# Move the V-window spreading DMAs of the transformer phase from the SP queue to the ACT queue, and adjust the ordering of the XV rearrangement

A Trainium2 kernel in raw Bass, reviewed for correctness before it was run.

## The reference

~~~python
import numpy as np
import jax
import jax.numpy as jnp
def _softmax(x, axis=-1):
    return jax.nn.softmax(x, axis=axis)
def _gelu(x):
    return jax.nn.gelu(x, approximate=True)
def _silu(x):
    return jax.nn.silu(x)
def _sigmoid(x):
    return jax.nn.sigmoid(x)
def _layernorm(x, axis=-1, eps=1e-05):
    m = jnp.mean(x, axis=axis, keepdims=True)
    v = jnp.var(x, axis=axis, keepdims=True)
    return (x - m) / jnp.sqrt(v + eps)
def _scatter_add(tgt, idx, src, axis=0):
    return tgt.at[idx].add(src)
def _segment_sum(src, seg, n):
    return jax.ops.segment_sum(src, seg, n)
kernel_name = 'mk_recurrent_d1_jaxref_r8_9fa15f'
def setup_inputs(seed: int=0):
    np.random.seed(seed)
    _w = jnp.asarray
    def _L0_attn_setup():
        import jax, jax.numpy as jnp
        import numpy as np
        DM, EXP, N, K, FRAC = (128, 2, 16, 4, 16)
        D = DM * EXP
        DTR = D // FRAC
        EPS = 1e-06
        def _mamba_block(x, rms_w, in_W, in_b, conv_w, conv_b, A_log, dbc_W, dbc_b, dup_W, dup_b, out_W, out_b):
            residual = x
            h = x * jax.lax.rsqrt(jnp.mean(x * x, axis=-1, keepdims=True) + EPS) * rms_w
            proj = h @ in_W + in_b
            x1, g = (proj[..., :D], proj[..., D:])
            xt = jnp.transpose(x1, (0, 2, 1))
            xc = jax.lax.conv_general_dilated(xt, conv_w[:, None, :], window_strides=(1,), padding=[(K - 1, 0)], feature_group_count=D, dimension_numbers=('NCH', 'OIH', 'NCH'))
            xc = xc + conv_b[:, None]
            x1 = jax.nn.silu(jnp.transpose(xc, (0, 2, 1)))
            A = -jnp.exp(A_log)
            dbc = x1 @ dbc_W + dbc_b
            delta, Bm, Cm = (dbc[..., :DTR], dbc[..., DTR:DTR + N], dbc[..., DTR + N:])
            delta = jax.nn.softplus(delta @ dup_W + dup_b)
            A_disc = jnp.exp(delta[..., None] * A)
            B_x = delta[..., None] * Bm[:, :, None, :] * x1[..., None]
            Ad_t = jnp.transpose(A_disc, (1, 0, 2, 3))
            Bx_t = jnp.transpose(B_x, (1, 0, 2, 3))
            def step(hc, inp):
                a, b = inp
                hc = a * hc + b
                return (hc, hc)
            h0 = jnp.zeros((x.shape[0], D, N), x1.dtype)
            _, hs = jax.lax.scan(step, h0, (Ad_t, Bx_t))
            y = jnp.einsum('tbdn,btn->btd', hs, Cm)
            y = jax.nn.silu(g) * y
            out = y @ out_W + out_b
            return out + residual
        key = jax.random.key(seed)
        ks = jax.random.split(key, 12)
        s = lambda fan: 1.0 / np.sqrt(fan)
        x = jax.random.normal(ks[0], (2, 128, DM), jnp.float32)
        rms_w = jnp.ones((DM,), jnp.float32)
        in_W = jax.random.normal(ks[1], (DM, 2 * D), jnp.float32) * s(DM)
        in_b = jax.random.normal(ks[2], (2 * D,), jnp.float32) * s(DM)
        conv_w = jax.random.normal(ks[3], (D, K), jnp.float32) * s(K)
        conv_b = jax.random.normal(ks[4], (D,), jnp.float32) * s(K)
        A_log = jnp.log(jnp.tile(jnp.arange(1, N + 1, dtype=jnp.float32), (D, 1)))
        dbc_W = jax.random.normal(ks[5], (D, DTR + 2 * N), jnp.float32) * s(D)
        dbc_b = jax.random.normal(ks[6], (DTR + 2 * N,), jnp.float32) * s(D)
        dup_W = jax.random.normal(ks[7], (DTR, D), jnp.float32) * s(DTR)
        dup_b = jax.random.normal(ks[8], (D,), jnp.float32) * s(DTR)
        out_W = jax.random.normal(ks[9], (D, DM), jnp.float32) * s(D)
        out_b = jax.random.normal(ks[10], (DM,), jnp.float32) * s(D)
        return dict(x=x, rms_w=rms_w, in_W=in_W, in_b=in_b, conv_w=conv_w, conv_b=conv_b, A_log=A_log, dbc_W=dbc_W, dbc_b=dbc_b, dup_W=dup_W, dup_b=dup_b, out_W=out_W, out_b=out_b)
    _L0_attn_in = _L0_attn_setup()
    def _L0_ffn_setup():
        import jax, jax.numpy as jnp
        import numpy as np
        DIM = 128
        DEPTH = 6
        HEADS = 16
        DIM_HEAD = 64
        WINDOW = 32
        INNER = HEADS * DIM_HEAD
        DIM_INNER = int(DIM * 4 * 2 / 3)
        QK_SCALE = 8.0
        def shift_tokens(t):
            a, s = jnp.split(t, 2, -1)
            s = jnp.pad(s, ((0, 0), (1, 0), (0, 0)))[:, :-1]
            return jnp.concatenate([a, s], -1)
        def l2norm(t):
            return t / jnp.maximum(jnp.linalg.norm(t, axis=-1, keepdims=True), 1e-12)
        def rotate_half(x):
            x1, x2 = jnp.split(x, 2, -1)
            return jnp.concatenate([-x2, x1], -1)
        def rotary_tables(n):
            half = jnp.arange(0, DIM_HEAD, 2, dtype=jnp.float32)
            inv_freq = 1.0 / 10000.0 ** (half / DIM_HEAD)
            t = jnp.arange(n, dtype=jnp.float32)
            freqs = t[:, None] * inv_freq[None, :]
            freqs = jnp.concatenate([freqs, freqs], -1)
            base_scale = (half + 0.4 * DIM_HEAD) / (1.4 * DIM_HEAD)
            power = (t - n // 2) / (WINDOW // 2)
            scale = base_scale[None, :] ** power[:, None]
            scale = jnp.concatenate([scale, scale], -1)
            return (freqs, scale)
        def local_attention(q, k, v):
            b, h, n, d = q.shape
            w = WINDOW
            nw = n // w
            bq = q.reshape(b, h, nw, w, d)
            bk = k.reshape(b, h, nw, w, d)
            bv = v.reshape(b, h, nw, w, d)
            def look(t):
                p = jnp.pad(t, ((0, 0), (0, 0), (1, 0), (0, 0), (0, 0)))
                return jnp.concatenate([p[:, :, :nw], p[:, :, 1:]], axis=3)
            bk2, bv2 = (look(bk), look(bv))
            seq = jnp.arange(n).reshape(nw, w)
            seq_p = jnp.pad(seq, ((1, 0), (0, 0)), constant_values=-1)
            jt = jnp.concatenate([seq_p[:nw], seq_p[1:]], axis=1)
            it = seq[:, :, None]
            jb = jt[:, None, :]
            mask = (it < jb) | (it > jb + w) | (jb == -1)
            sim = jnp.einsum('bhwie,bhwje->bhwij', bq, bk2) * QK_SCALE
            sim = jnp.where(mask, -jnp.finfo(sim.dtype).max, sim)
            attn = jax.nn.softmax(sim, -1)
            out = jnp.einsum('bhwij,bhwje->bhwie', attn, bv2)
            return out.reshape(b, h, n, d)
        def attn_layer(x, Wqkv, qs, ksc, Wo):
            b, n, _ = x.shape
            qkv = x @ Wqkv
            q, k, v = jnp.split(qkv, 3, -1)
            sh = lambda t: t.reshape(b, n, HEADS, DIM_HEAD).transpose(0, 2, 1, 3)
            q, k, v = (sh(q), sh(k), sh(v))
            q = l2norm(q) * qs
            k = l2norm(k) * ksc
            freqs, scale = rotary_tables(n)
            cos, sin = (jnp.cos(freqs), jnp.sin(freqs))
            q = q * cos * scale + rotate_half(q) * sin * scale
            inv = 1.0 / scale
            k = k * cos * inv + rotate_half(k) * sin * inv
            out = local_attention(q, k, v)
            out = out.transpose(0, 2, 1, 3).reshape(b, n, INNER)
            return out @ Wo
        def ffn_layer(x, g, bln, W1, b1, W2, b2):
            mu = x.mean(-1, keepdims=True)
            var = ((x - mu) ** 2).mean(-1, keepdims=True)
            xn = (x - mu) / jnp.sqrt(var + 1e-05) * g + bln
            hg = xn @ W1 + b1
            a, gate = jnp.split(hg, 2, -1)
            return a * jax.nn.gelu(gate, approximate=False) @ W2 + b2
        key = jax.random.key(seed)
        ks = jax.random.split(key, 8)
        B, N = (2, 256)
        init = lambda k, shape: jax.random.normal(k, shape, jnp.float32) * 0.02
        return {'x': jax.random.normal(ks[0], (B, N, DIM), jnp.float32), 'Wqkv': init(ks[1], (DEPTH, DIM, 3 * INNER)), 'q_scale': jnp.ones((DEPTH, DIM_HEAD), jnp.float32), 'k_scale': jnp.ones((DEPTH, DIM_HEAD), jnp.float32), 'Wo': init(ks[2], (DEPTH, INNER, DIM)), 'ln_g': jnp.ones((DEPTH, DIM), jnp.float32), 'ln_b': jnp.zeros((DEPTH, DIM), jnp.float32), 'W1': init(ks[3], (DEPTH, DIM, 2 * DIM_INNER)), 'b1': jnp.zeros((DEPTH, 2 * DIM_INNER), jnp.float32), 'W2': init(ks[4], (DEPTH, DIM_INNER, DIM)), 'b2': jnp.zeros((DEPTH, DIM), jnp.float32)}
    _L0_ffn_in = _L0_ffn_setup()
    _d = {'L0_attn_x': _L0_attn_in['x'], 'L0_attn_rms_w': _L0_attn_in['rms_w'], 'L0_attn_in_W': _L0_attn_in['in_W'], 'L0_attn_in_b': _L0_attn_in['in_b'], 'L0_attn_conv_w': _L0_attn_in['conv_w'], 'L0_attn_conv_b': _L0_attn_in['conv_b'], 'L0_attn_A_log': _L0_attn_in['A_log'], 'L0_attn_dbc_W': _L0_attn_in['dbc_W'], 'L0_attn_dbc_b': _L0_attn_in['dbc_b'], 'L0_attn_dup_W': _L0_attn_in['dup_W'], 'L0_attn_dup_b': _L0_attn_in['dup_b'], 'L0_attn_out_W': _L0_attn_in['out_W'], 'L0_attn_out_b': _L0_attn_in['out_b'], 'L0_ffn_Wqkv': _L0_ffn_in['Wqkv'], 'L0_ffn_q_scale': _L0_ffn_in['q_scale'], 'L0_ffn_k_scale': _L0_ffn_in['k_scale'], 'L0_ffn_Wo': _L0_ffn_in['Wo'], 'L0_ffn_ln_g': _L0_ffn_in['ln_g'], 'L0_ffn_ln_b': _L0_ffn_in['ln_b'], 'L0_ffn_W1': _L0_ffn_in['W1'], 'L0_ffn_b1': _L0_ffn_in['b1'], 'L0_ffn_W2': _L0_ffn_in['W2'], 'L0_ffn_b2': _L0_ffn_in['b2']}
    _x0 = _d['L0_attn_x']
    _d['L0_attn_x'] = jax.random.normal(jax.random.fold_in(jax.random.key(seed), 1), (8, 256, 128), dtype=_x0.dtype)
    del _x0
    return _d
def reference(L0_attn_x, L0_attn_rms_w, L0_attn_in_W, L0_attn_in_b, L0_attn_conv_w, L0_attn_conv_b, L0_attn_A_log, L0_attn_dbc_W, L0_attn_dbc_b, L0_attn_dup_W, L0_attn_dup_b, L0_attn_out_W, L0_attn_out_b, L0_ffn_Wqkv, L0_ffn_q_scale, L0_ffn_k_scale, L0_ffn_Wo, L0_ffn_ln_g, L0_ffn_ln_b, L0_ffn_W1, L0_ffn_b1, L0_ffn_W2, L0_ffn_b2):
    def _L0_attn_ref(x, rms_w, in_W, in_b, conv_w, conv_b, A_log, dbc_W, dbc_b, dup_W, dup_b, out_W, out_b):
        import jax, jax.numpy as jnp
        import numpy as np
        DM, EXP, N, K, FRAC = (128, 2, 16, 4, 16)
        D = DM * EXP
        DTR = D // FRAC
        EPS = 1e-06
        def _mamba_block(x, rms_w, in_W, in_b, conv_w, conv_b, A_log, dbc_W, dbc_b, dup_W, dup_b, out_W, out_b):
            residual = x
            h = x * jax.lax.rsqrt(jnp.mean(x * x, axis=-1, keepdims=True) + EPS) * rms_w
            proj = h @ in_W + in_b
            x1, g = (proj[..., :D], proj[..., D:])
            xt = jnp.transpose(x1, (0, 2, 1))
            xc = jax.lax.conv_general_dilated(xt, conv_w[:, None, :], window_strides=(1,), padding=[(K - 1, 0)], feature_group_count=D, dimension_numbers=('NCH', 'OIH', 'NCH'))
            xc = xc + conv_b[:, None]
            x1 = jax.nn.silu(jnp.transpose(xc, (0, 2, 1)))
            A = -jnp.exp(A_log)
            dbc = x1 @ dbc_W + dbc_b
            delta, Bm, Cm = (dbc[..., :DTR], dbc[..., DTR:DTR + N], dbc[..., DTR + N:])
            delta = jax.nn.softplus(delta @ dup_W + dup_b)
            A_disc = jnp.exp(delta[..., None] * A)
            B_x = delta[..., None] * Bm[:, :, None, :] * x1[..., None]
            Ad_t = jnp.transpose(A_disc, (1, 0, 2, 3))
            Bx_t = jnp.transpose(B_x, (1, 0, 2, 3))
            def step(hc, inp):
                a, b = inp
                hc = a * hc + b
                return (hc, hc)
            h0 = jnp.zeros((x.shape[0], D, N), x1.dtype)
            _, hs = jax.lax.scan(step, h0, (Ad_t, Bx_t))
            y = jnp.einsum('tbdn,btn->btd', hs, Cm)
            y = jax.nn.silu(g) * y
            out = y @ out_W + out_b
            return out + residual
        return _mamba_block(x, rms_w, in_W, in_b, conv_w, conv_b, A_log, dbc_W, dbc_b, dup_W, dup_b, out_W, out_b)
    def _L0_ffn_ref(x, Wqkv, q_scale, k_scale, Wo, ln_g, ln_b, W1, b1, W2, b2):
        import jax, jax.numpy as jnp
        import numpy as np
        DIM = 128
        DEPTH = 6
        HEADS = 16
        DIM_HEAD = 64
        WINDOW = 32
        INNER = HEADS * DIM_HEAD
        DIM_INNER = int(DIM * 4 * 2 / 3)
        QK_SCALE = 8.0
        def shift_tokens(t):
            a, s = jnp.split(t, 2, -1)
            s = jnp.pad(s, ((0, 0), (1, 0), (0, 0)))[:, :-1]
            return jnp.concatenate([a, s], -1)
        def l2norm(t):
            return t / jnp.maximum(jnp.linalg.norm(t, axis=-1, keepdims=True), 1e-12)
        def rotate_half(x):
            x1, x2 = jnp.split(x, 2, -1)
            return jnp.concatenate([-x2, x1], -1)
        def rotary_tables(n):
            half = jnp.arange(0, DIM_HEAD, 2, dtype=jnp.float32)
            inv_freq = 1.0 / 10000.0 ** (half / DIM_HEAD)
            t = jnp.arange(n, dtype=jnp.float32)
            freqs = t[:, None] * inv_freq[None, :]
            freqs = jnp.concatenate([freqs, freqs], -1)
            base_scale = (half + 0.4 * DIM_HEAD) / (1.4 * DIM_HEAD)
            power = (t - n // 2) / (WINDOW // 2)
            scale = base_scale[None, :] ** power[:, None]
            scale = jnp.concatenate([scale, scale], -1)
            return (freqs, scale)
        def local_attention(q, k, v):
            b, h, n, d = q.shape
            w = WINDOW
            nw = n // w
            bq = q.reshape(b, h, nw, w, d)
            bk = k.reshape(b, h, nw, w, d)
            bv = v.reshape(b, h, nw, w, d)
            def look(t):
                p = jnp.pad(t, ((0, 0), (0, 0), (1, 0), (0, 0), (0, 0)))
                return jnp.concatenate([p[:, :, :nw], p[:, :, 1:]], axis=3)
            bk2, bv2 = (look(bk), look(bv))
            seq = jnp.arange(n).reshape(nw, w)
            seq_p = jnp.pad(seq, ((1, 0), (0, 0)), constant_values=-1)
            jt = jnp.concatenate([seq_p[:nw], seq_p[1:]], axis=1)
            it = seq[:, :, None]
            jb = jt[:, None, :]
            mask = (it < jb) | (it > jb + w) | (jb == -1)
            sim = jnp.einsum('bhwie,bhwje->bhwij', bq, bk2) * QK_SCALE
            sim = jnp.where(mask, -jnp.finfo(sim.dtype).max, sim)
            attn = jax.nn.softmax(sim, -1)
            out = jnp.einsum('bhwij,bhwje->bhwie', attn, bv2)
            return out.reshape(b, h, n, d)
        def attn_layer(x, Wqkv, qs, ksc, Wo):
            b, n, _ = x.shape
            qkv = x @ Wqkv
            q, k, v = jnp.split(qkv, 3, -1)
            sh = lambda t: t.reshape(b, n, HEADS, DIM_HEAD).transpose(0, 2, 1, 3)
            q, k, v = (sh(q), sh(k), sh(v))
            q = l2norm(q) * qs
            k = l2norm(k) * ksc
            freqs, scale = rotary_tables(n)
            cos, sin = (jnp.cos(freqs), jnp.sin(freqs))
            q = q * cos * scale + rotate_half(q) * sin * scale
            inv = 1.0 / scale
            k = k * cos * inv + rotate_half(k) * sin * inv
            out = local_attention(q, k, v)
            out = out.transpose(0, 2, 1, 3).reshape(b, n, INNER)
            return out @ Wo
        def ffn_layer(x, g, bln, W1, b1, W2, b2):
            mu = x.mean(-1, keepdims=True)
            var = ((x - mu) ** 2).mean(-1, keepdims=True)
            xn = (x - mu) / jnp.sqrt(var + 1e-05) * g + bln
            hg = xn @ W1 + b1
            a, gate = jnp.split(hg, 2, -1)
            return a * jax.nn.gelu(gate, approximate=False) @ W2 + b2
        for i in range(DEPTH):
            x = attn_layer(shift_tokens(x), Wqkv[i], q_scale[i], k_scale[i], Wo[i]) + x
            x = ffn_layer(shift_tokens(x), ln_g[i], ln_b[i], W1[i], b1[i], W2[i], b2[i]) + x
        return x
    x = L0_attn_x
    xn = _layernorm(x, axis=-1)
    s = _L0_attn_ref(xn, L0_attn_rms_w, L0_attn_in_W, L0_attn_in_b, L0_attn_conv_w, L0_attn_conv_b, L0_attn_A_log, L0_attn_dbc_W, L0_attn_dbc_b, L0_attn_dup_W, L0_attn_dup_b, L0_attn_out_W, L0_attn_out_b)
    g = _silu(_L0_ffn_ref(xn, L0_ffn_Wqkv, L0_ffn_q_scale, L0_ffn_k_scale, L0_ffn_Wo, L0_ffn_ln_g, L0_ffn_ln_b, L0_ffn_W1, L0_ffn_b1, L0_ffn_W2, L0_ffn_b2))
    x = x + s * g
    return x
_drawn_inputs = setup_inputs
def setup_inputs(seed=0):
    import zlib
    import numpy as np
    out = dict(_drawn_inputs(seed))
    spreads = {'L0_attn_rms_w': (1.0, 0.2),
     'L0_ffn_q_scale': (1.0, 0.6),
     'L0_ffn_k_scale': (1.0, 0.6),
     'L0_ffn_ln_g': (1.0, 0.6),
     'L0_ffn_ln_b': (0.0, 0.8),
     'L0_ffn_b1': (0.0, 0.8),
     'L0_ffn_b2': (0.0, 0.1)}
    factors = {'L0_ffn_W1': 4.065, 'L0_ffn_W2': 4.029}
    for name, (base, spread) in spreads.items():
        noise = np.random.default_rng([zlib.crc32(name.encode()), seed]).standard_normal(out[name].shape)
        drawn = base * np.exp(spread * noise) if base else spread * noise
        out[name] = jnp.asarray(drawn.astype(out[name].dtype))
    for name, factor in factors.items():
        out[name] = (out[name] * factor).astype(out[name].dtype)
    return out
~~~

## The kernel before

This version passed the check below.

Parts that the change does not touch are left out, as marked.

~~~python
from contextlib import ExitStack
import numpy as np
import concourse.bass as bass
from concourse import mybir
ALU = mybir.AluOpType
ACT = mybir.ActivationFunctionType
AX_X = mybir.AxisListType.X
F32 = mybir.dt.float32
BF16 = mybir.dt.bfloat16
F32R = mybir.dt.float32r
P = 128
LN_EXP = "natural_log_exp_and_others"
NB, SEQ, DM = 8, 256, 128
TILES = SEQ // P
DEPTH, HEADS, DH, WIN = 6, 16, 64, 32
INNER = HEADS * DH
GROUPS, GH = 4, 4
FFI = int(DM * 4 * 2 / 3)
FFC = [(0, 128), (128, 128), (256, FFI - 256)]
STEPS = DEPTH * NB
DI, NST, KC, DTR = 256, 16, 4, 16
DBLK = DI // P
NP_ = 4
PIECES = NST // NP_
QK_SCALE = 8.0
MASKED = -1e37
VH = DH + 1
MVEC = 10 + DBLK * (KC + NST)
NVEC = 9
T_USES = ["OT3p", "TR00", "TR01", "TR10", "TR11", "PT0", "TR20", "TR21", "PT1", "OT0", "TR30", "TR31", "PT2", "OT1",
          "PT3", "OT2"]
TPOS = {name: n for n, name in enumerate(T_USES)}
V_IN = 7 * 16
class Memory:
    def __init__(self, nc, ctx):
        self.nc, self.ctx = nc, ctx
    def sb(self, name, shape, dt=F32):
        return self.ctx.enter_context(self.nc.sbuf_tensor(name, shape, dt))
    def sem(self, name):
        return self.ctx.enter_context(self.nc.semaphore(name))
def mamba_phase(nc, t, banks, ident, XT, ST):
    NI = NB * TILES
    with ExitStack() as ctx:
# ... lines 44 to 66 left out
        XN = m.sb("XN", [P, NI, DM])
        HN = m.sb("HN", [P, NI, DM])
        HT = m.sb("HT", [P, NB, SEQ])
# ... lines 70 to 103 left out
        PJ, PC = 8, 7
# ... lines 105 to 110 left out
        SMALL_IN = 16 * len(loads)
        block = ctx.enter_context(nc.Block())
        @block.sync
        def _(sp):
            sp.dma_start(xin[:], t["x"].rearrange("b (i p) n -> p (b i) n", p=P)).then_inc(x_in, 16)
            for dst, src in loads:
                sp.dma_start(dst, src).then_inc(small_in, 16)
        @block.gpsimd
        def _(pool):
# ... lines 120 to 130 left out
        def pe_batch(pe, b, first, last):
# ... lines 132 to 134 left out
            for c in range(DBLK):
                if c == 1 and not first:
                    pe.wait_ge(out_added, b)
                    bk = proj[1]
                else:
                    bk = done(2 if c == 0 else 1, c)
                pe.matmul(bk[:, 0:SEQ], inW[:, (DBLK + c) * P:(DBLK + c + 1) * P], HT[:, b, :], start=True, stop=True)\
                  .then_inc(proj_full, 1)
# ... lines 143 to 162 left out
            for k in range(PIECES + 1):
# ... lines 164 to 170 left out
                if k > 0:
# ... lines 172 to 178 left out
                    mm.then_inc(y_full, 1)
            bk = done(6 if last else 8, 1)
            pe.wait_ge(yg_done, DBLK * b + DBLK)
            for c in range(DBLK):
# ... lines 183 to 185 left out
        def _(pe):
            pe.wait_ge(small_in, SMALL_IN)
            for n in range(8):
                pe.wait_ge(norm_done, n // 4 + 1)
                if n >= 2:
                    pe.wait_ge(tp_copied, n - 1)
                src = XN if n < 4 else HN
                for j in range(4):
                    mm = pe.transpose(proj[n % 2][:, j * P:(j + 1) * P], src[:, 4 * (n % 4) + j, :], ident[:])
                mm.then_inc(tp_full, 1)
            pe.wait_ge(tp_copied, 8)
# ... lines 197 to 201 left out
        def act_x1(act, b, first):
            for c in range(DBLK):
                act.wait_ge(proj_full, c + 1 if first else b * PJ + c)
                if not first:
                    act.wait_ge(conv_done, DBLK * b)
# ... lines 207 to 254 left out
        def _(act):
# ... lines 256 to 263 left out
            for n in range(8):
                act.wait_ge(tp_full, n + 1)
                src = proj[n % 2][:].rearrange("p (b t) -> p b t", t=SEQ)
                i = n % 4
                if n < 4:
                    act.activation(XT[0:DH, 2 * i:2 * i + 2, 0:SEQ], src[0:DH], ACT.Copy)
                    act.activation(XT[DH:, 2 * i:2 * i + 2, 1:], src[DH:], ACT.Copy).then_inc(tp_copied, 1)
                else:
                    act.activation(HT[:, 2 * i:2 * i + 2, :], src, ACT.Identity, scale=rmsw).then_inc(tp_copied, 1)
            act_x1(act, 0, True)
            act_conv(act, 0)
# ... lines 275 to 278 left out
        LINKS = (KC - 1) * DBLK + 4 * DBLK + 1 + DBLK + PIECES * DBLK
        def dve_conv(dve, b, first, link):
            for c in range(DBLK):
# ... lines 282 to 286 left out
                for k in range(1, KC):
                    ins = dve.scalar_tensor_tensor(cv[:, c, :], x1p[:, c, k:k + SEQ], cvw[:, c, k:k + 1],
                                                   cv[:, c, :], ALU.mult, ALU.add)
                    if k < KC - 1:
                        link(ins)
                    else:
                        ins.then_inc(conv_done, 1)
        def dve_silu(dve, b, c, src, e, dst, e_done, done, link):
            dve.wait_ge(e_done, DBLK * b + c + 1)
            link(dve.tensor_scalar(den[:, c, :], e[:, c, :], 1.0, None, ALU.add))
            link(dve.reciprocal(den[:, c, :], den[:, c, :]))
            dve.tensor_tensor(dst[:, c, :], src[:, c, :], den[:, c, :], ALU.mult).then_inc(done, 1)
        def dve_batch(dve, b, first, last, before):
            count = [before]
# ... lines 301 to 356 left out
            if not last:
                dve_silu(dve, b + 1, 1, cv, ce, x1s, cexp_done, x1_done, link)
            dve.wait_ge(proj_full, b * PJ + (8 if last else 10))
            for h in range(2):
                r = slice(h * DH, (h + 1) * DH)
# ... lines 362 to 412 left out
def transformer_phase(nc, t, R, T, C0, SB, OB, ident, XT):
    with ExitStack() as ctx:
        m = Memory(nc, ctx)
        S = {name: m.sem(name) for name in (
            "qk_full", "v_full", "t_full", "s_full", "o_full", "c_full",
            "sq_done", "v_copied", "t_copied", "ex_done", "sqx_done", "yv_done", "ge_done", "yq_done",
            "mul_done", "ss_done", "ssc_done", "rinv_done", "sb_done", "no_done",
            "ra_done", "xc_done", "xn_done", "gate_done", "rf_done",
            "rs_done", "nm_done", "rt_done", "v_in0", "v_in1", "dve_link", "act_link")}
        identb = m.sb("identb", [P, P], BF16)
        maskb = m.sb("maskb", [P, 2 * TILES * 2 * WIN], BF16)
        rot = m.sb("rot", [P, 2, TILES, 2, DH])
        mean = m.sb("mean", [P, P])
# ... lines 426 to 435 left out
        XV = m.sb("XV", [P, NB, TILES, P])
        AB = m.sb("AB", [P, 2, 8, 512])
        ssq = m.sb("ssq", [P, 64])
        ssc = m.sb("ssc", [P, 64])
        lnq = m.sb("lnq", [P, 64])
        yq = m.sb("yq", [P, 64])
        yq2 = m.sb("yq2", [P, 64])
        tq = m.sb("tq", [P, 64])
        rinv = m.sb("rinv", [P, 64])
        qkT = m.sb("qkT", [P, 2, 4, WIN + SEQ])
        V = m.sb("V", [P, 2, 4, HEADS, VH])
        mx = m.sb("mx", [P, 8])
        Pb = m.sb("Pb", [P, 2, 8, 2 * WIN])
        PT = m.sb("PT", [P, 2, GH, P])
        rden = m.sb("rden", [P, TILES, GH])
        On = m.sb("On", [P, 2, TILES, GH * DH])
        OT = m.sb("OT", [P, 2 * GROUPS, 2, SEQ])
        xc = m.sb("xc", [P, 2, SEQ])
        sqx = m.sb("sqx", [P, 2, SEQ])
        yv = m.sb("yv", [P, 2, SEQ])
        yv2 = sqx
        ge = m.sb("ge", [P, 3, 512])
        ebias = m.sb("ebias", [P, 1])
        eps = m.sb("eps", [P, 1])
        xv_in = m.sem("xv_in")
        const_in, wqkv_in = m.sem("const_in"), m.sem("wqkv_in")
        wo_in, w1_in, w2_in = m.sem("wo_in"), m.sem("w1_in"), m.sem("w2_in")
        pool_set, mask_set = m.sem("pool_set"), m.sem("mask_set")
        POOL_SET = 8
        loads = [(yv[:, 0, :], t["c_mask"]), (rot[:], t["c_rot"]),
                 (vecs[:], t["layer_vecs"]),
                 (qks[:, :, 0, :], t["q_scale"].partition_broadcast(P)),
                 (qks[:, :, 1, :], t["k_scale"].partition_broadcast(P))]
        CONST_IN = 16 * len(loads)
        def pair_even(i):
            return (i - 2) // 2 if 2 <= i <= STEPS and i % 2 == 0 else None
        def pair_odd(i):
            return (i - 3) // 2 if 3 <= i <= STEPS + 1 and i % 2 == 1 else None
        def xpair(p):
            b = 2 * (p % (NB // 2))
            return XT[:, b:b + 2, 0:SEQ]
        def xhalf(p, h):
            b = 2 * (p % (NB // 2))
            return XT[h * DH:(h + 1) * DH, b:b + 2, h:h + SEQ]
        block = ctx.enter_context(nc.Block())
        @block.sync
        def _(sp):
            def load_qkv(l):
                w = t["Wqkv"][l]
                dst = wqkv[:, l % 2, 0:2 * INNER].rearrange("p (g c n) -> p g c n", g=GROUPS, c=2)
                for c in range(2):
                    sp.dma_start(dst[:, :, c, :], w[:, c * INNER:(c + 1) * INNER]
                                 .rearrange("p (g n) -> p g n", g=GROUPS)).then_inc(wqkv_in, 16)
                sp.dma_start(wqkv[:, l % 2, 2 * INNER:], w[:, 2 * INNER:]).then_inc(wqkv_in, 16)
            def load_wo(l):
                sp.dma_start(wo[:], t["Wo"][l].rearrange("(c p) n -> p c n", p=P)).then_inc(wo_in, 16)
            def load_w1(l):
                sp.dma_start(w1[:], t["W1"][l]).then_inc(w1_in, 16)
            def load_w2(l):
                sp.dma_start(w2[:, 0:2, :], t["W2"][l][0:2 * P, :].rearrange("(c p) n -> p c n", p=P))\
                  .then_inc(w2_in, 16)
                sp.dma_start(w2[0:FFI - 2 * P, 2, :], t["W2"][l][2 * P:FFI, :]).then_inc(w2_in, 16)
            def spread_v(s):
                v_in = S[f"v_in{s % 2}"]
                a = V[:, s % 2]
                sp.wait_ge(S["v_copied"], 4 * s + 2)
                for dst, q, src in ((0, 1, 0), (2, 0, 1), (0, 3, 2), (2, 2, 3)):
                    sp.dma_start(a[q * WIN:(q + 1) * WIN, dst], a[src * WIN:(src + 1) * WIN, 1]).then_inc(v_in, 16)
                sp.wait_ge(S["v_copied"], 4 * s + 4)
                for dst, q, src in ((2, 1, 0), (0, 2, 1), (2, 3, 2)):
                    sp.dma_start(a[q * WIN:(q + 1) * WIN, dst], a[src * WIN:(src + 1) * WIN, 3]).then_inc(v_in, 16)
            def arrange_x(q):
                for h in range(TILES):
                    for b in (2 * q, 2 * q + 1):
                        sp.dma_start(XV[:, b % NB, h, :].rearrange("p (t r) -> p t r", t=TILES),
                                     XT[:, b % NB, 0:SEQ].rearrange("p (t h r) -> p t h r", t=TILES, h=2)[:, :, h, :])\
                          .then_inc(xv_in, 16)
            load_qkv(0)
            for q in range(NB // 2):
                arrange_x(q)
            for dst, src in loads:
                sp.dma_start(dst, src).then_inc(const_in, 16)
            load_wo(0)
            load_w1(0)
            load_w2(0)
            sp.wait_ge(wqkv_in, 48)
            load_qkv(1)
            sp.wait_ge(pool_set, POOL_SET)
            for i in range(-1, STEPS + 2):
                l = i // NB
                p = (i - 4) // 2
                if i >= 4 and i % 2 == 0 and 2 * p + NB < STEPS:
                    sp.wait_ge(S["rf_done"], 2 * p + 2)
                    arrange_x(p + NB // 2)
                if 0 <= i + 1 < STEPS:
                    spread_v(i + 1)
                if i >= NB and i % NB == 1 and l < DEPTH:
                    sp.wait_ge(S["c_full"], 10 * pair_even(i - 1) + 1)
                    sp.wait_ge(wo_in, 16 * l)
                    load_wo(l)
                    sp.wait_ge(wqkv_in, 48 * l + 48)
                    if l + 1 < DEPTH:
                        load_qkv(l + 1)
                if i >= NB and i % NB == 2 and l < DEPTH:
                    sp.wait_ge(S["c_full"], 10 * pair_odd(i - 1) + 10)
                    sp.wait_ge(w1_in, 16 * l)
                    sp.wait_ge(w2_in, 32 * l)
                    load_w1(l)
                    load_w2(l)
        def pe_iter(pe, i):
            s = i + 1
            nxt, att = 0 <= s < STEPS, 0 <= i < STEPS
            pe_, po = pair_even(i), pair_odd(i)
            layer = s // NB
            def qk(u):
                n = 8 * s + u
                if u == 0:
                    pe.wait_ge(wqkv_in, 48 * layer + 48)
                    if layer > 0:
                        pe.wait_ge(S["rf_done"], 2 * ((s - NB) // 2 + 1))
                if u < 2:
                    if s > 0:
                        pe.wait_ge(S["v_copied"], 4 * s - 1 + u)
                else:
                    pe.wait_ge(S["mul_done"], n - 1)
                pe.matmul(R[u % 2][:], XT[:, s % NB, (u % 2) * P:(u % 2 + 1) * P],
                          wqkv[:, layer % 2, (u // 2) * 512:(u // 2 + 1) * 512], start=True, stop=True)\
                  .then_inc(S["qk_full"], 1)
            def v(n):
                if n < 2:
                    pe.wait_ge(S["mul_done"], 8 * s + 7 + n)
                else:
                    pe.wait_ge(S["v_copied"], 4 * s + n - 1)
                hf = n % 2
                if n == 0:
                    pe.wait_ge(xv_in, 64 * (s // 2 + 1))
                pe.matmul(R[n % 2][:], XV[:, s % NB, n // 2, :], wqkv[:, layer % 2, 2 * INNER + hf * 512:2 * INNER + (hf + 1) * 512],
                          start=True, stop=True).then_inc(S["v_full"], 1)
            def t_use(ev):
                n = 16 * i + TPOS[ev]
                if n > 1:
                    pe.wait_ge(S["t_copied"], n - 1)
            def tr(g, tl):
                t_use(f"TR{g}{tl}")
                pe.wait_ge(S["nm_done"], 8 * i + 2 * g + tl + 1)
                for c in range(4):
                    mm = pe.transpose(T[:, c * P:(c + 1) * P], AB[:, i % 2, 2 * g + tl, c * P:(c + 1) * P], ident[:])
                mm.then_inc(S["t_full"], 1)
            def scores(g):
                pe.wait_ge(S["t_copied"], 16 * i + TPOS[f"TR{g}1"])
                if 4 * i + g > 0:
                    pe.wait_ge(S["sb_done"], 4 * i + g)
                for odd in range(2):
                    pe.matmul(SB[:, odd, 0:SEQ], identb[:], maskb[:], start=True, stop=False, skip_group_check=True)
                for c in range(2):
                    for tl in range(TILES):
                        for w in range(4):
                            tok, col = tl * P + w * WIN, (TILES * c + tl) * 2 * WIN
                            for odd in range(2):
                                p0 = DH * odd
                                mm = pe.matmul(SB[w * WIN:(w + 1) * WIN, odd, col:col + 2 * WIN],
                                               qkT[p0:p0 + DH, g % 2, c, WIN + tok:2 * WIN + tok],
                                               qkT[p0:p0 + DH, g % 2, 2 + c, tok:tok + 2 * WIN],
                                               start=False, stop=True, skip_group_check=True)
                mm.then_inc(S["s_full"], 1)
# ... lines 601 to 607 left out
            def ov(g):
# ... lines 609 to 611 left out
                if g == 0:
                    pe.wait_ge(S[f"v_in{i % 2}"], V_IN * (i // 2 + 1))
                for k in range(GH):
                    hl = 2 * (k % 2) + k // 2
                    for w in range(4):
                        for tl in range(TILES):
                            mm = pe.matmul(OB[w * WIN:(w + 1) * WIN, tl, hl * VH:(hl + 1) * VH],
                                           PT[2 * WIN * tl:2 * WIN * (tl + 1), g % 2, k, w * WIN:(w + 1) * WIN],
                                           V[2 * WIN * tl:2 * WIN * (tl + 1), i % 2, w, GH * g + hl, :],
                                           start=True, stop=True, skip_group_check=True)
                mm.then_inc(S["o_full"], 1)
            def ot(ev):
                step = i - 1 if ev == "OT3p" else i
                g = int(ev[2])
                t_use(ev)
# ... lines 627 to 632 left out
            def w_out(g):
                if g == 0:
                    if pe_ > 0:
                        pe.wait_ge(S["rf_done"], 2 * pe_)
                    pe.wait_ge(wo_in, 16 * (2 * pe_ // NB) + 16)
                pe.wait_ge(S["t_copied"], 16 * i if g == 3 else 16 * (i - 1) + TPOS[f"OT{g}"])
                for k in (2 * g, 2 * g + 1):
                    mm = pe.matmul(C0[:], wo[:, k, :], OT[:, k].rearrange("p b t -> p (b t)"), start=k == 0, stop=k == 7)
# ... lines 641 to 645 left out
            def var_x():
                pe.wait_ge(S["sqx_done"], pe_ + 1)
                pe.matmul(C0[:], mean[:], sqx[:].rearrange("p b t -> p (b t)"), start=True, stop=True)\
                  .then_inc(S["c_full"], 1)
            def w_1(c, half):
                f0, n = FFC[c]
                if half:
                    if c == 0:
                        pe.wait_ge(S["xn_done"], po + 1)
                        pe.wait_ge(w1_in, 16 * (2 * po // NB) + 16)
                    else:
                        pe.wait_ge(S["ge_done"], 3 * po + c)
                elif c == 0:
                    pe.wait_ge(S["ge_done"], 3 * po + 3)
                else:
                    pe.wait_ge(S["gate_done"], 3 * po + c)
                pe.matmul(C0[0:n, :], w1[:, half * FFI + f0:half * FFI + f0 + n], xc[:].rearrange("p b t -> p (b t)"),
                          start=True, stop=True).then_inc(S["c_full"], 1)
            def w_2():
# ... lines 665 to 669 left out
            ev, od = pe_ is not None, po is not None
            if 1 <= i <= STEPS:
                ot("OT3p")
            if nxt:
# ... lines 674 to 737 left out
            if nxt:
                v(0)
            if ev:
                var_x()
            if od:
                w_1(2, 0)
            if att:
                ptr(3)
            if nxt:
                v(1)
            if att:
                ot("OT2")
                ov(3)
            if nxt:
                v(2)
            if od:
                w_2()
            if nxt:
                v(3)
        def act_iter(act, i, links):
            s = i + 1
            nxt, att = 0 <= s < STEPS, 0 <= i < STEPS
            pe_, po = pair_even(i), pair_odd(i)
            ev, od = pe_ is not None, po is not None
            def square_qk(u):
                n = 8 * s + u
                act.wait_ge(S["qk_full"], n + 1)
                if n >= 2:
                    act.wait_ge(S["ss_done"], n - 1)
                act.activation(sq[:, u % 2, :], R[u % 2][:], ACT.Square).then_inc(S["sq_done"], 1)
            def copy_tr(g, tl):
                act.wait_ge(S["t_full"], 16 * i + TPOS[f"TR{g}{tl}"])
                if 4 * i + g >= 2:
                    act.wait_ge(S["s_full"], 4 * i + g - 1)
                act.activation(qkT[:, g % 2, :, WIN + tl * P:WIN + (tl + 1) * P],
                               T.rearrange("p (c t) -> p c t", t=P), ACT.Copy).then_inc(S["t_copied"], 1)
            def exp_p(g):
                act.wait_ge(S["sb_done"], 4 * i + g + 1)
                act.activation(Pb[:, g % 2], Pb[:, g % 2], ACT.Exp, scale=QK_SCALE / 4.0).then_inc(S["ex_done"], 1)
            def copy_pt(g):
                act.wait_ge(S["t_full"], 16 * i + TPOS[f"PT{g}"])
                if 4 * i + g >= 2:
                    act.wait_ge(S["o_full"], 4 * i + g - 1)
                act.activation(PT[:, g % 2], T.rearrange("p (k j) -> p k j", j=P), ACT.Copy).then_inc(S["t_copied"], 1)
            def copy_ot(evn):
                step = i - 1 if evn == "OT3p" else i
                g = int(evn[2])
                act.wait_ge(S["t_full"], 16 * i + TPOS[evn])
                if step >= 2:
                    act.wait_ge(S["c_full"], 10 * (step // 2 - 1) + 1)
                act.activation(OT[:, 2 * g:2 * g + 2, step % 2, :], T.rearrange("p (c t) -> p c t", c=2), ACT.Copy)\
                   .then_inc(S["t_copied"], 1)
            def copy_v(n):
                act.wait_ge(S["v_full"], 4 * s + n + 1)
                if s >= 2:
                    act.wait_ge(S["o_full"], 4 * (s - 1))
                act.activation(V[:, s % 2, 1 + 2 * (n // 2), 8 * (n % 2):8 * (n % 2) + 8, 0:DH],
                               R[n % 2].rearrange("p (h d) -> p h d", h=8), ACT.Copy).then_inc(S["v_copied"], 1)
            def link(ins):
                links[0] += 1
                ins.then_inc(S["act_link"], 1)
                act.wait_ge(S["act_link"], links[0])
            def guess_q():
                act.wait_ge(S["ssc_done"], s + 1)
                link(act.activation(lnq[:], ssc[:], ACT.Ln, scale=2.0 ** 16))
                link(act.activation(yq[:], lnq[:], ACT.Exp, scale=-0.5, bias=ebias[:]))
                act.activation(yq2[:], yq[:], ACT.Square).then_inc(S["yq_done"], 1)
            def square_x():
                act.wait_ge(S["xc_done"], pe_ + 1)
                act.activation(sqx[:], xc[:], ACT.Square).then_inc(S["sqx_done"], 1)
            def guess_v():
                act.wait_ge(S["c_full"], 10 * pe_ + 3)
                link(act.activation(yv[:], C0.rearrange("p (b t) -> p b t", b=2), ACT.Ln, bias=eps[:]))
                link(act.activation(yv[:], yv[:], ACT.Exp, scale=-0.5))
                act.activation(yv2[:], yv[:], ACT.Square).then_inc(S["yv_done"], 1)
            def gelu(c):
                f0, n = FFC[c]
                act.wait_ge(S["c_full"], 10 * po + 4 + c)
                if po > 0:
                    act.wait_ge(S["c_full"], 10 * po)
                act.activation(ge[0:n, c, :], C0[0:n, :], ACT.Gelu, bias=vecs[0:n, 2 * po // NB, 6 + c:7 + c])\
                   .then_inc(S["ge_done"], 1)
            if 1 <= i <= STEPS:
                copy_ot("OT3p")
            if nxt:
                square_qk(0)
            if att:
                copy_tr(0, 0)
            if nxt:
                square_qk(1)
            if att:
                copy_tr(0, 1)
                copy_tr(1, 0)
            if nxt:
                square_qk(2)
            if att:
                exp_p(0)
                copy_tr(1, 1)
            if nxt:
                square_qk(3)
            if att:
                copy_pt(0)
                exp_p(1)
            if od:
                gelu(0)
            if att:
                copy_tr(2, 0)
            if nxt:
                square_qk(4)
            if od:
                gelu(1)
            if att:
                copy_tr(2, 1)
                copy_pt(1)
            if nxt:
                square_qk(5)
            if od:
                gelu(2)
                act.preload_act_table_set(LN_EXP)
            if att:
                copy_ot("OT0")
                exp_p(2)
                copy_tr(3, 0)
            if nxt:
                square_qk(6)
            if ev:
                square_x()
            if att:
                copy_tr(3, 1)
                copy_pt(2)
            if nxt:
                square_qk(7)
            if att:
                exp_p(3)
                copy_ot("OT1")
            if nxt:
                copy_v(0)
            if att:
                copy_pt(3)
            if nxt:
                guess_q()
            if ev:
                guess_v()
            if nxt:
                copy_v(1)
            if att:
                copy_ot("OT2")
            if nxt:
                copy_v(2)
                copy_v(3)
        def dve_iter(dve, i, links):
            s = i + 1
            nxt, att = 0 <= s < STEPS, 0 <= i < STEPS
            pe_, po = pair_even(i), pair_odd(i)
            ev, od = pe_ is not None, po is not None
            def unit(u):
                n = 8 * s + u
                if s % NB == 0 and u == 0:
                    dve.wait_ge(S["rt_done"], 2 * TILES * (s // NB + 1))
                dve.wait_ge(S["sq_done"], n + 1)
                if n >= 2:
                    dve.wait_ge(S["rs_done"], n - 1)
                tab = rt[:, (s // NB) % 2]
                dve.tensor_tensor(qc[:, u % 2, :], R[u % 2][:], tab[:, 0, u % 2, :], ALU.mult)
                dve.tensor_tensor(qn[:, u % 2, :].rearrange("p (h z d) -> p h z d", h=8, z=2)[:, :, ::-1, :],
                                  R[u % 2].rearrange("p (h z d) -> p h z d", h=8, z=2),
                                  tab[:, 1, u % 2, :].rearrange("p (h z d) -> p h z d", h=8, z=2), ALU.mult)\
                   .then_inc(S["mul_done"], 1)
                dve.reduce_sum(ssq[:, 8 * u:8 * u + 8], sq[:, u % 2, :].rearrange("p (h d) -> p h d", d=DH), AX_X)\
                   .then_inc(S["ss_done"], 1)
            def guard_q():
                dve.wait_ge(S["ss_done"], 8 * s + 8)
                if s > 0:
                    dve.wait_ge(S["yq_done"], s)
                dve.tensor_scalar(ssc[:], ssq[:], 1e-24, None, ALU.max).then_inc(S["ssc_done"], 1)
            def link(ins):
                links[0] += 1
                ins.then_inc(S["dve_link"], 1)
                dve.wait_ge(S["dve_link"], links[0])
            def norm_q():
                dve.wait_ge(S["yq_done"], s + 1)
                link(dve.tensor_tensor(tq[:], ssc[:], yq2[:], ALU.mult))
                if s > 0:
                    dve.wait_ge(S["nm_done"], 8 * s)
                dve.scalar_tensor_tensor(rinv[:], tq[:], 3.0, yq[:], ALU.subtract, ALU.mult).then_inc(S["rinv_done"], 1)
            def softmax(g):
                dve.wait_ge(S["s_full"], 4 * i + g + 1)
                src = SB[:, :, 0:SEQ].rearrange("p o (h j) -> p o h j", h=4)
                link(dve.reduce_max(mx[:].rearrange("p (o h) -> p o h", o=2), src, AX_X))
                if 4 * i + g >= 2:
                    dve.wait_ge(S["t_full"], 16 * i + TPOS[f"PT{g - 2}"] if g >= 2 else 16 * (i - 1) + TPOS[f"PT{g + 2}"])
                dve.tensor_tensor(Pb[:, g % 2].rearrange("p (o h) j -> p o h j", o=2), src,
                                  mx[:].rearrange("p (o h e) -> p o h e", o=2, e=1).broadcast_to([P, 2, 4, 2 * WIN]),
                                  ALU.subtract).then_inc(S["sb_done"], 1)
            def norm_o(step, g):
                dve.wait_ge(S["o_full"], 4 * step + g + 1)
                o = OB[:, :, 0:GH * VH].rearrange("p t (h d) -> p t h d", h=GH)
                link(dve.reciprocal(rden[:], o[:, :, :, DH]))
                if g >= 2:
                    dve.wait_ge(S["t_full"], 16 * step + TPOS[f"OT{g - 2}"])
                elif step > 0:
                    dve.wait_ge(S["t_full"], 16 * (step - 1) + TPOS["OT2"] if g == 0 else 16 * step + TPOS["OT3p"])
                dve.tensor_tensor(On[:, g % 2].rearrange("p t (h d) -> p t h d", h=GH),
                                  o[:, :, :, 0:DH],
                                  rden[:].rearrange("p t (h e) -> p t h e", e=1).broadcast_to([P, TILES, GH, DH]), ALU.mult)\
                   .then_inc(S["no_done"], 1)
            def res_attention():
                dve.wait_ge(S["c_full"], 10 * pe_ + 1)
                for h in range(2):
                    dve.tensor_tensor(xhalf(pe_, h), C0[h * DH:(h + 1) * DH].rearrange("p (b t) -> p b t", b=2),
                                      xhalf(pe_, h), ALU.add).then_inc(S["ra_done"], 1)
            def center():
                dve.wait_ge(S["c_full"], 10 * pe_ + 2)
# ... lines 951 to 966 left out
            def res_ff(p):
                dve.wait_ge(S["c_full"], 10 * p + 10)
                for h in range(2):
                    r = slice(h * DH, (h + 1) * DH)
                    dve.scalar_tensor_tensor(xhalf(p, h), C0[r].rearrange("p (b t) -> p b t", b=2),
                                             vecs[r, 2 * p // NB, 2:3], xhalf(p, h), ALU.add, ALU.add)\
                       .then_inc(S["rf_done"], 1)
            if 1 <= i <= STEPS:
                norm_o(i - 1, 3)
            if i >= 4 and i % 2 == 0:
# ... lines 977 to 1018 left out
        def pool_iter(pool, i):
            s = i + 1
            nxt, att = 0 <= s < STEPS, 0 <= i < STEPS
            def tables(l):
                if l >= 2:
# ... lines 1024 to 1062 left out
        def _(pool):
# ... lines 1064 to 1066 left out
            for g in range(2):
                pool.memset(qkT[:, g, :, 0:WIN], 0.0).then_inc(pool_set, 1)
                pool.memset(V[:, g, :, :, DH:], 1.0).then_inc(pool_set, 1)
            pool.wait_ge(pool_set, POOL_SET - 1)
            pool.memset(V[0:WIN, :, 0, :, 0:DH], 0.0).then_inc(pool_set, 1)
            pool.wait_ge(pool_set, POOL_SET)
            pool.wait_ge(const_in, CONST_IN)
            for i in range(-1, STEPS + 2):
                pool_iter(pool, i)
        @block.tensor
        def _(pe):
            pe.wait_ge(const_in, CONST_IN)
            pe.wait_ge(pool_set, POOL_SET)
            pe.wait_ge(mask_set, 2)
            for i in range(-1, STEPS + 2):
                pe_iter(pe, i)
        @block.scalar
        def _(act):
# ... lines 1085 to 1087 left out
            act.wait_ge(pool_set, POOL_SET)
            for i in range(-1, STEPS + 2):
                act_iter(act, i, links)
        @block.vector
        def _(dve):
# ... lines 1093 to 1095 left out
            dve.tensor_copy(identb[:], ident[:]).then_inc(mask_set, 1)
            for i in range(-1, STEPS + 3):
                dve_iter(dve, i, links)
def gate_phase(nc, t, banks, ident, XT, ST):
    with ExitStack() as ctx:
        m = Memory(nc, ctx)
        CH = NB // 2
# ... lines 1103 to 1151 left out
        def _(sp):
            dst = t["out"].rearrange("b (i p) n -> p (b i) n", p=P)
            src = t["x"].rearrange("b (i p) n -> p (b i) n", p=P)
            for h in range(2):
                sp.dma_start(xin[:, 8 * h:8 * h + 8, :], src[:, 8 * h:8 * h + 8, :]).then_inc(x_in, 16)
            for c in range(CH):
                sp.wait_ge(o_done, c + 1)
                if c >= 1:
                    sp.wait_ge(stored, 16 * c)
                sp.dma_start(dst[:, 4 * c:4 * c + 4, :], out[:, c % 2]).then_inc(stored, 16)
            sp.wait_ge(stored, 16 * CH)
def kernel_body(nc, t):
    with ExitStack() as ctx:
        m = Memory(nc, ctx)
        ident = m.sb("ident", [P, P])
        XT = m.sb("XT", [P, NB, SEQ + 1])
        ST = m.sb("ST", [P, NB, SEQ])
        single = [ctx.enter_context(nc.psum_tensor(f"bank{i}", [P, 512], F32)) for i in range(4)]
        scores = ctx.enter_context(nc.psum_tensor("bank45", [P, 2, 512], F32))
        values = ctx.enter_context(nc.psum_tensor("bank67", [P, 2, 512], F32))
# ... lines 1172 to 1176 left out
def constants():
    f = np.float32
    n = SEQ
    half = np.arange(0, DH, 2, dtype=f)
    inv_freq = (f(1.0) / np.power(f(10000.0), half / f(DH))).astype(f)
    tok = np.arange(n, dtype=f)
    fr = (tok[:, None] * inv_freq[None, :]).astype(f)
    fr = np.concatenate([fr, fr], -1)
    base_scale = (half + f(0.4 * DH)) / f(1.4 * DH)
    power = (tok - f(n // 2)) / f(WIN // 2)
    scale = np.power(base_scale[None, :], power[:, None]).astype(f)
    scale = np.concatenate([scale, scale], -1)
# ... lines 1189 to 1191 left out
    for c, sc in enumerate((scale, (f(1.0) / scale).astype(f))):
        for z, tr in enumerate((cos, sin)):
            tab[:, z, :, c, :] = (tr * sc).astype(f).reshape(TILES, P, DH).transpose(1, 0, 2)
    mask = np.zeros((P, GH // 2, TILES, 2 * WIN), f)
    i, j = np.arange(P)[:, None] % WIN, np.arange(2 * WIN)[None, :]
    bad = (j < i) | (j > i + WIN)
    mask[:] = np.where(bad, f(MASKED), f(0))[:, None, None, :]
    mask[0:WIN, :, 0, 0:WIN] = MASKED
    K = DTR + 2 * NST
    sel = np.zeros((K, 2 * NST, P), f)
# ... lines 1202 to 1204 left out
_INS = {"x": "L0_attn_x", "rms_w": "L0_attn_rms_w", "in_W": "L0_attn_in_W", "in_b": "L0_attn_in_b",
# ... lines 1206 to 1222 left out
PACKED = ("in_b", "conv_b", "dup_b", "out_b", "rms_w", "conv_w", "A_log", "ln_g", "ln_b", "b2", "b1")
def kernel(**inputs):
# ... lines 1225 to 1232 left out
    for short, a in {**laid, **constants()}.items():
        a = np.ascontiguousarray(a)
        arrays[f"in_{short}"] = a
        t[short] = nc.dram_tensor(f"in_{short}", a.shape, mybir.dt.from_np(a.dtype), kind="ExternalInput").ap()
    t["out"] = nc.dram_tensor("out_0", given["x"].shape, F32, kind="ExternalOutput").ap()
# ... lines 1238 to 1241 left out
~~~

## The change

The seven SBUF-to-SBUF DMAs per step that copy V blocks into neighbouring partition quarters are now issued by the scalar engine, which also writes the source blocks. Each half is issued after its two `copy_v` activations, so the moves no longer queue behind weight loads and `arrange_x` on SP. SP no longer follows the steps through `v_copied`. It therefore takes an explicit wait on `xv_in` before each new `arrange_x`, so that only one round of that semaphore is in flight.

~~~diff
--- before.py
+++ after.py
@@ -494,17 +494,8 @@
             def load_w2(l):
                 sp.dma_start(w2[:, 0:2, :], t["W2"][l][0:2 * P, :].rearrange("(c p) n -> p c n", p=P))\
                   .then_inc(w2_in, 16)
                 sp.dma_start(w2[0:FFI - 2 * P, 2, :], t["W2"][l][2 * P:FFI, :]).then_inc(w2_in, 16)
-            def spread_v(s):
-                v_in = S[f"v_in{s % 2}"]
-                a = V[:, s % 2]
-                sp.wait_ge(S["v_copied"], 4 * s + 2)
-                for dst, q, src in ((0, 1, 0), (2, 0, 1), (0, 3, 2), (2, 2, 3)):
-                    sp.dma_start(a[q * WIN:(q + 1) * WIN, dst], a[src * WIN:(src + 1) * WIN, 1]).then_inc(v_in, 16)
-                sp.wait_ge(S["v_copied"], 4 * s + 4)
-                for dst, q, src in ((2, 1, 0), (0, 2, 1), (2, 3, 2)):
-                    sp.dma_start(a[q * WIN:(q + 1) * WIN, dst], a[src * WIN:(src + 1) * WIN, 3]).then_inc(v_in, 16)
             def arrange_x(q):
                 for h in range(TILES):
                     for b in (2 * q, 2 * q + 1):
                         sp.dma_start(XV[:, b % NB, h, :].rearrange("p (t r) -> p t r", t=TILES),
@@ -525,11 +516,10 @@
                 l = i // NB
                 p = (i - 4) // 2
                 if i >= 4 and i % 2 == 0 and 2 * p + NB < STEPS:
                     sp.wait_ge(S["rf_done"], 2 * p + 2)
+                    sp.wait_ge(xv_in, 64 * (p + NB // 2))
                     arrange_x(p + NB // 2)
-                if 0 <= i + 1 < STEPS:
-                    spread_v(i + 1)
                 if i >= NB and i % NB == 1 and l < DEPTH:
                     sp.wait_ge(S["c_full"], 10 * pair_even(i - 1) + 1)
                     sp.wait_ge(wo_in, 16 * l)
                     load_wo(l)
@@ -796,8 +786,16 @@
             def link(ins):
                 links[0] += 1
                 ins.then_inc(S["act_link"], 1)
                 act.wait_ge(S["act_link"], links[0])
+            def spread_v(half):
+                v_in = S[f"v_in{s % 2}"]
+                a = V[:, s % 2]
+                act.wait_ge(S["v_copied"], 4 * s + 2 * half + 2)
+                moves = ((2, 1, 0), (0, 2, 1), (2, 3, 2)) if half else ((0, 1, 0), (2, 0, 1), (0, 3, 2), (2, 2, 3))
+                for dst, q, src in moves:
+                    act.dma_start(a[q * WIN:(q + 1) * WIN, dst], a[src * WIN:(src + 1) * WIN, 1 + 2 * half])\
+                       .then_inc(v_in, 16)
             def guess_q():
                 act.wait_ge(S["ssc_done"], s + 1)
                 link(act.activation(lnq[:], ssc[:], ACT.Ln, scale=2.0 ** 16))
                 link(act.activation(yq[:], lnq[:], ACT.Exp, scale=-0.5, bias=ebias[:]))
@@ -882,10 +880,12 @@
                 copy_v(1)
             if att:
                 copy_ot("OT2")
             if nxt:
+                spread_v(0)
                 copy_v(2)
                 copy_v(3)
+                spread_v(1)
         def dve_iter(dve, i, links):
             s = i + 1
             nxt, att = 0 <= s < STEPS, 0 <= i < STEPS
             pe_, po = pair_even(i), pair_odd(i)
~~~

## The check

The check is the build for the chip, then a run in the instruction-level simulator with its race detector on. The run must end, and the outputs must be finite and agree with the reference within bounds. The ways it can end:

A. it passes
B. a data race: two accesses to the same memory (SBUF, PSUM or DRAM) that nothing orders, a PSUM bank conflict among them
C. a semaphore race: a wait that different increments can meet, or an increment or clear that is not ordered with a wait and can change what the wait sees
D. deadlock or hang: instructions wait on each other for ever, whether the build finds the cycle, the simulator stops, or the run times out
E. NaN or inf turns up in an output or on the way
F. wrong values: finite, but they differ from the reference by more than the check allows
G. a read of memory that was never written or still holds another tile's data, or an access out of bounds
H. the build refuses the kernel: no space, an operand or instruction that the hardware rules do not allow, or a check of the builder such as low-precision accumulation
I. the chip stops the program with an error

## The review, before the run

**V, written by ACT and DMA, read by PE (highest risk).**
- `copy_v(0)` and `copy_v(1)` fill slot 1, and `copy_v(2)` and `copy_v(3)` fill slot 3. `spread_v(half)` first runs `act.wait_ge(S["v_copied"], 4 * s + 2 * half + 2)`.
- That gives 4s+2 after slot 1 and 4s+4 after slot 3, the same values SP used. The wait is needed even on ACT, because issuing a DMA does not wait for the activation's write.
- `v_copied` is raised only by activations placed earlier in ACT's own stream, so the wait cannot block for ever.
- Sources: `1 + 2 * half` gives slots 1 and 3, as before.
- Destinations: half 0 writes slot 0 quarters 1 and 3, and slot 2 quarters 0 and 2. Half 1 writes slot 2 quarters 1 and 3, and slot 0 quarter 2. All are disjoint, and none touches slot 1 or 3 while `copy_v(2)` and `copy_v(3)` run.
- Slot 0 quarter 0 keeps the pool's zeros. ACT waits `pool_set` before its loop, so the zeros and the ones column are in place.

**Reuse of V by parity.** For s≥2 `copy_v` waits `o_full >= 4 * (s - 1)`, so `ov` of step s-2 is finished before ACT issues any move into the same half. Step s+2 waits `o_full >= 4 * (s + 1)`. That follows PE's `v_in` wait for step s, so the sources are not overwritten while a DMA reads them.

**`v_in0` / `v_in1` counts.** There are 4+3 DMAs of 16, which is 112 = `V_IN`. PE waits `V_IN * (i // 2 + 1)`, and step 47 needs 24·112 = 2688, exactly what is issued. Rounds of one parity cannot overlap, by the `o_full` chain, so no wait can be met by a later round's increments.

**Order that SP lost.** This is the place that deserves the least trust, since the old `v_copied` waits paced SP.
- `arrange_x(p+4)` overwrites the XV slots of steps 2p and 2p+1. SP waits `rf_done >= 2p+2`, which follows `c_full >= 10p+10`, raised by PE at iteration 2p+3. PE's `qk(1)` for step 2p+2 already waited `v_copied >= 8p+8`, so all reads of step 2p+1 are finished.
- XT is read after both `rf_done` halves. Its next writer, `res_attention`, depends on `ov`, then on `v_copied`, then on `v(0)`'s `xv_in` wait, so the DMA has landed.
- `xv_in`: each `arrange_x` adds 4·16 = 64. At i=4 SP waits 256, the four initial rounds. At i=6 it waits 320, which includes `arrange_x(4)`, and so on. Every value is already issued, so there is no hang.
- With that wait, increments of a new round start only after the earlier total is reached, so PE's `64 * (s // 2 + 1)` stays unambiguous. The four initial rounds in flight together are unchanged from the version that passed.
- `load_qkv(l+1)` at i=8l+1 overwrites layer l-1's half, last read for step 8l-1 at iteration 8l-2. SP waits `c_full` of the pair's `w_out` at iteration 8l, which is later on PE, plus `wqkv_in >= 48l+48`.
- `load_wo`, `load_w1` and `load_w2` each keep their own `c_full` and load-semaphore waits. None relied on the spread.

**Deadlock.** SP now waits for strictly less, apart from its own earlier DMAs. ACT's new waits concern only its own finished work. The spread for step i+1 is issued at the end of ACT's iteration i, and PE needs it in iteration i+1.

**Build.** A plain same-dtype copy from ACT is a hardware-DGE DMA, which the Trainium skill's page "DMA: Bandwidth & Descriptors" allows from SP and ACT. The access patterns are the old ones: [32, 16, 65], partitions in dim 0 only. `s`, `S` and `V` are in scope, and no call to the old SP function remains.

**Numerics and end of phase.** The values moved are unchanged. PE consumes the last `v_in` and `xv_in` totals before the block ends.

Chances: A 92%, B 3%, C 2%, D 1%, E 0.3%, F 0.6%, G 0.3%, H 0.6%, I 0.2%.

Forecast: A.

## The result

The version passed the check. It also gave the right result on a Trainium2 chip.

## An earlier try

An earlier version of this change failed with a semaphore race:

~~~text
SemaphoreRace: PE (I-7415) waits for semaphore $163 xv_in >= 320, which can be met by SP (I-1633) (incremented it to 272), SP (I-1634) (incremented it to 288), SP (I-1635) (incremented it to 304), SP (I-1636) (incremented it to 320) and also by SP (I-1638) (incremented it to 336), SP (I-1639) (incremented it to 352), SP (I-1640) (incremented it to 368), SP (I-1641) (incremented it to 384): on hardware the wait may pass after either.
~~~

From that version to this one:

~~~diff
--- before.py
+++ after.py
@@ -511,18 +511,19 @@
             load_w2(0)
             sp.wait_ge(wqkv_in, 48)
             load_qkv(1)
             sp.wait_ge(pool_set, POOL_SET)
             for i in range(-1, STEPS + 2):
                 l = i // NB
                 p = (i - 4) // 2
                 if i >= 4 and i % 2 == 0 and 2 * p + NB < STEPS:
                     sp.wait_ge(S["rf_done"], 2 * p + 2)
+                    sp.wait_ge(xv_in, 64 * (p + NB // 2))
                     arrange_x(p + NB // 2)
                 if i >= NB and i % NB == 1 and l < DEPTH:
                     sp.wait_ge(S["c_full"], 10 * pair_even(i - 1) + 1)
                     sp.wait_ge(wo_in, 16 * l)
                     load_wo(l)
                     sp.wait_ge(wqkv_in, 48 * l + 48)
                     if l + 1 < DEPTH:
                         load_qkv(l + 1)
                 if i >= NB and i % NB == 2 and l < DEPTH:
~~~

## Which parts matter

Each of these was run through the same check:

- the change without its part at lines 498 to 506 (from `def spread_v(s):`) of the kernel before: passed the check

## Why

**The `xv_in` rounds.** This place decides the outcome, and the earlier try settles it. Without `sp.wait_ge(xv_in, 64 * (p + NB // 2))` the same code failed on PE's wait for `xv_in >= 320`.

Each `arrange_x` adds 4·16 = 64. The four opening calls end at 256. The increments 272 to 320 belong to `arrange_x(4)`, issued in SP trip i=4, where p=0. The increments 336 to 384 belong to `arrange_x(5)`, issued in trip i=6, where p=1.

PE asks for 320 in `v(0)` at s=8 and s=9, since `64 * (s // 2 + 1)` is 320 for both. Trip 6 of SP needs only `rf_done >= 4`. That follows `c_full >= 20`, which PE raises in its trip i=5, before it reaches s=8. So both rounds could be in flight at PE's wait.

The count could then reach 320 with some of round 5's increments while part of round 4 had not landed. PE could then read old bytes of `XV`. The Trainium skill's page "DMA: Bandwidth & Descriptors" describes this fault for two in-flight DMAs that share a semaphore.

With the added line, trip 6 waits for 64·(1+4) = 320 before it issues `arrange_x(5)`, so only round 4 can complete 320. Every such wait asks for a total already issued, starting at 256 in trip 4, so SP cannot hang on it. The last call is `arrange_x(23)`. The total is then 24·64 = 1536, which is what PE asks for at s=47.

**Why the kernel before passed without that line.** This is inferred from code order. In trip 4 the old SP issued `arrange_x(4)` and then `spread_v(5)` on the same queue. PE waits for step 5's `v_in1` in `ov(0)` of trip 5, before `w_2` leads to `rf_done >= 4`. If the checker orders completions along one queue, that wait also covered `arrange_x(4)`.

Moving the spreads to ACT removed that cover. The old `v_copied` waits do not supply it: `spread_v(6)` in trip 5 waits for 28, and PE's `xv_in` wait behind that value is 256.

The four opening calls still have a similar cover. The `const_in` loads follow them on SP, and PE starts with `pe.wait_ge(const_in, CONST_IN)`.

**The moves on ACT.** `act.wait_ge(S["v_copied"], 4 * s + 2 * half + 2)` puts each half behind both of its copies. Without it the DMA could be issued before the activation's write had landed (not run).

Half 0 reads slot 1 and half 1 reads slot 3. Their seven destinations in slots 0 and 2 are disjoint and avoid the zeroed quarter 0 of slot 0.

**Reuse of `V` and of `v_in`.** For s ≥ 2, `copy_v` waits `o_full >= 4 * (s - 1)`, so `ov` of step s-2 is finished before the same parity is refilled. PE's `v_in` wait precedes that `ov`, so rounds of one parity do not mix. Each round adds 7·16 = 112 = `V_IN`. A single missing move would leave PE's wait unmet (not run).

**The run with a part left out.** It kept the old SP definition of `spread_v` while its call stayed removed. That definition is dead code, so its pass says nothing about ordering.

The evidence does not separately test the `v_copied` wait, the `o_full` wait or the queue-order explanation.

## On a chip

The version gave the right result on a Trainium2 chip, but one right run does not exclude a rare timing. The four opening `arrange_x` rounds still share `xv_in` in flight and rest on the later `const_in` wait. The skill's DMA page says completion is not FIFO per issuing engine, though each increment lands after earlier writes of its own SDMA engine, so that cover depends on which engines the DMAs use.

## The review in hindsight

The forecast of A was right. The deciding step was "With that wait, increments of a new round start only after the earlier total is reached", worked out with 256 and 320. The earlier try shows that this line separates pass from failure.

The review left two points open. It said rightly that the "old `v_copied` waits paced SP", but did not ask what had ordered the `xv_in` rounds. Those waits did not: `spread_v(6)` waits for 28, and PE's `xv_in` wait behind that is only 256. What the old code had was spread DMAs queued behind `arrange_x` on SP, with PE waiting on their `v_in`.

The review also closed the opening rounds with "unchanged from the version that passed" and named no line. The printed code offers one: the `const_in` loads come after them on SP, and PE waits for `CONST_IN` before its loop.

## What to carry to other kernels

When DMAs move from one issuing queue to another, list what their completion waits had also covered on the old queue, not only the waits that move with them. For every semaphore fed by several rounds of DMAs, where a consumer waits for the total of only some of them, check that a new round cannot be issued before the earlier total has arrived, or that an earlier wait of the consumer already covers the rounds, as `const_in` does for the opening ones here; otherwise mixed increments can meet a consumer's wait. A wait by the issuing engine on its own earlier total, before each new round, is one way to keep the rounds apart; check that this total is already issued by then, and separately that the old contents of the destination have been read.
